# A change to a kernel

A Trainium2 kernel in raw Bass. Each change is traced through the code before it is run; then its result is given, and at the end why.

## The inputs

The reference program's inputs, by name, type and shape:

~~~text
x: float32 [4, 512, 256]
ctx_768: float32 [4, 64, 192]
L0_xattn_pre_w1: float32 [192, 256]
L0_xattn_pre_w2: float32 [256, 256]
L0_xattn_norm_w: float32 [4, 256]
L0_xattn_in_proj_w: float32 [4, 1024, 256]
L0_xattn_conv_w: float32 [4, 512, 4]
L0_xattn_conv_b: float32 [4, 512]
L0_xattn_x_proj_w: float32 [4, 48, 512]
L0_xattn_dt_proj_w: float32 [4, 512, 16]
L0_xattn_dt_proj_b: float32 [4, 512]
L0_xattn_A_log: float32 [4, 512, 16]
L0_xattn_D_param: float32 [4, 512]
L0_xattn_out_proj_w: float32 [4, 256, 512]
L0_xattn_final_norm_w: float32 [256]
L1_xattn_ln1_w: float32 [256]
L1_xattn_ln1_b: float32 [256]
L1_xattn_ln2_w: float32 [192]
L1_xattn_ln2_b: float32 [192]
L1_xattn_ln3_w: float32 [256]
L1_xattn_ln3_b: float32 [256]
L1_xattn_Wq: float32 [256, 256]
L1_xattn_Wkv: float32 [192, 512]
L1_xattn_Wproj: float32 [256, 256]
L1_xattn_bproj: float32 [256]
L1_xattn_W1: float32 [256, 1024]
L1_xattn_b1: float32 [1024]
L1_xattn_W2: float32 [1024, 256]
L1_xattn_b2: float32 [256]
~~~

## The kernel

This version passes the check below. Parts that the changes do not touch are left out, as marked.

~~~python
from contextlib import ExitStack
import concourse.bass as bass
from concourse import mybir
F32 = mybir.dt.float32
BF16 = mybir.dt.bfloat16
U32 = mybir.dt.uint32
ALU = mybir.AluOpType
ACT = mybir.ActivationFunctionType
AX_X = mybir.AxisListType.X
P = 128
B = 4
S = 512
PRE = 64
T = PRE + S
HALF = T // 2
D = 256
KD = D // P
DC = 192
KC = 2
PC = DC // KC
DI = 2 * D
ET = DI // P
NS = 16
R = D // 16
NX = R + 2 * NS
TAPS = 4
L = 4
UNITS = L * B
W = ET * T
BANK = 512
EPS = 1e-5
SMALL = 2.0 ** -6
HEADS = 16
HD = D // HEADS
GH = 8
HID = 4 * D
KH = HID // P
LN_EXP = "natural_log_exp_and_others"
SLOTS = 4
def mamba_xattn_kernel(nc, xT, ctxT, pre_w1, pre_w2, norm_w, in_w, conv_w, conv_b, x_w, dt_w, dt_b,
                       a_log, d_skip, out_w, fin_w, ln1, ln2, ln3, wq, wkv, wproj, bproj, w1, b1, w2, b2,
                       outT):
    with ExitStack() as top:
        def sb(name, shape, dt=F32, ctx=top):
            return ctx.enter_context(nc.sbuf_tensor(name, shape, dt))
        def sem(name):
            return top.enter_context(nc.semaphore(name))
        h = sb("h", [P, KD, B, T])
        ones = sb("ones", [P, P])
        ident = sb("ident", [P, P])
        mamba_layers(nc, top, h, ones, ident, xT, ctxT, pre_w1, pre_w2, norm_w, in_w, conv_w, conv_b,
# ... lines 52 to 54 left out
def mamba_layers(nc, top, h, ones, ident, xT, ctxT, pre_w1, pre_w2, norm_w, in_w, conv_w, conv_b,
                 x_w, dt_w, dt_b, a_log, d_skip, out_w):
    with ExitStack() as ctx:
        def sb(name, shape, dt=F32):
            return ctx.enter_context(nc.sbuf_tensor(name, shape, dt))
        def psum(name, shape):
            return ctx.enter_context(nc.psum_tensor(name, shape, F32))
        def sem(name):
            return top.enter_context(nc.semaphore(name))
# ... lines 64 to 67 left out
        NPA = ET * TAPS + ET + ET + KD
        par_all = sb("par_all", [P, L, NPA])
        par = sb("par", [P, NPA])
        dskip = sb("dskip", [P, L, ET])
        nega_all = sb("nega_all", [P, L, ET * NS])
        nega = sb("nega", [P, ET * NS])
        cw = lambda et, k: par[:, et * TAPS + k:et * TAPS + k + 1]
        cb = lambda et: par[:, ET * TAPS + et:ET * TAPS + et + 1]
        dtb = lambda et: par[:, ET * TAPS + ET + et:ET * TAPS + ET + et + 1]
        nw = lambda kd: par[:, ET * TAPS + 2 * ET + kd:ET * TAPS + 2 * ET + kd + 1]
        xc = [sb(f"xc{p}", [P, ET, T]) for p in range(2)]
        sz = [sb(f"sz{p}", [P, ET, T]) for p in range(2)]
        dt = [sb(f"dt{p}", [P, ET, T]) for p in range(2)]
        u = [sb(f"u{p}", [P, ET, T]) for p in range(2)]
        bcs = [sb(f"bcs{p}", [3 * 2 * NS, T], BF16) for p in range(2)]
        wexp = sb("wexp", [P, ET, T])
        ser = sb("ser", [P, ET, T])
        xn = wexp[:, 2:2 + KD, :]
        sq = ser[:, 0:KD, :]
        xraw = [wexp[:, 0, :], wexp[:, 1, :], ser[:, 2, :], ser[:, 3, :]]
        rest = ser[0:2 * NS, 0, :]
        rstd = sb("rstd", [P, T])
        xdbl = rstd[0:NX, :]
        eps = sb("eps", [P, 1])
        carrier = sb("carrier", [P, 1])
        pick = sb("pick", [3 * 2 * NS, 2 * NS], BF16)
        dA = [sb(f"dA{p}", [P, ET, T]) for p in range(3)]
        st = [sb(f"st{p}", [P, ET, T]) for p in range(SLOTS)]
        Bs = [sb(f"Bs{p}", [P, T]) for p in range(2)]
        Cs = [sb(f"Cs{p}", [P, T]) for p in range(SLOTS)]
        flat0 = st[0][:].rearrange("p e t -> p (e t)")
        flat1 = st[1][:].rearrange("p e t -> p (e t)")
        pw1 = flat0[0:PC, 0:KC * D].rearrange("p (k d) -> p k d", k=KC)
        pw2 = flat0[:, 512:512 + KD * D].rearrange("p (k d) -> p k d", k=KD)
        cT = flat1[0:PC, 0:KC * B * PRE].rearrange("p (k t) -> p k t", k=KC)
        p1 = flat1[:, 512:512 + KD * B * PRE].rearrange("p (k t) -> p k t", k=KD)
        y_ps = psum("y_ps", [P, 5 * BANK])
        bc_ps = psum("bc_ps", [P, 2, BANK])
        pj_ps = psum("pj_ps", [P, BANK])
        x_in = sem("x_in")
        pre_in = sem("pre_in")
        par_in = sem("par_in")
        wA_in = sem("wA_in")
        wO_in = sem("wO_in")
        consts = sem("consts")
        zeroed = sem("zeroed")
        pre_mm = sem("pre_mm")
        pre_act = sem("pre_act")
# ... lines 116 to 133 left out
        xdbl_ok = sem("xdbl_ok")
        part_op = sem("part_op")
        dt_mm = sem("dt_mm")
        dtx_ok = sem("dtx_ok")
        sp_act = sem("sp_act")
        sp_op = sem("sp_op")
        ser_op = sem("ser_op")
        u_ok = sem("u_ok")
        bc_mm = sem("bc_mm")
        b_ok = sem("b_ok")
        c_ok = sem("c_ok")
        dA_ok = sem("dA_ok")
        dbu_ok = sem("dbu_ok")
        scanned = sem("scanned")
        c_mul = sem("c_mul")
        y_mm = sem("y_mm")
        y_out = sem("y_out")
        y_skip = sem("y_skip")
        gated = sem("gated")
        op_mm = sem("op_mm")
        op_out = sem("op_out")
        res_ok = sem("res_ok")
        SP_ACT, SER, PART = 6, 10, 5
        PLAN = ((0, None, (0,)), (0, "ss", (0, 1)), (2, "xi", (0, 1, 2)), (3, "xi", (3, 4)), (4, "xi", (5,)), (4, "op", (0,)),
                (5, "xi", (6,)), (5, "op", (1,)), (6, "xi", (7,)), (6, "op", (2,)), (7, "z", (0,)), (7, "op", (3,)),
                (8, "z", (1, 2, 3)), (9, "z", (4, 5)), (9, "xp", (0,)), (10, "xp", (1,)), (10, "dt", (0, 1)),
                (11, "dt", (2, 3)), (11, "z", (6,)), (12, "dt", (4, 5)), (13, "z", (7,)), (13, "dt", (6, 7)))
        FIRST = [(kind, c) for kind, n in (("ss", 2), ("xi", 2 * ET), ("z", 2 * ET), ("xp", 2), ("dt", 2 * ET))
                 for c in range(n)]
        AHEAD_BANKS = 4
        plan = [[(kind, c) if kind else None for at, kind, cs in PLAN if at == n for c in cs] for n in range(NS)]
        KINDS = {"ss": (ss_mm, ln_ms, 2), "xi": (xi_mm, xraw_ok, 2 * ET), "z": (z_mm, z_copied, 2 * ET),
                 "xp": (xp_mm, xdbl_ok, 2), "dt": (dt_mm, dtx_ok, 2 * ET), "op": (op_mm, op_out, 2 * KD)}
        DA_SLOT = [n % 3 for n in range(NS - 1)] + [1]
        DA_PREV = [max(m for m in range(-NS, n) if DA_SLOT[m % NS] == DA_SLOT[n]) for n in range(NS)]
        DECAYS = [(1,), (2, 3)] + [(n + 2,) for n in range(2, NS - 2)] + [(), (NS,)]
        CONVS = (3, 4, 6, 7)
        LAG = 2
        hs = lambda half: slice(HALF * half, HALF * half + HALF)
        def chunks(i, ahead):
            has_op = not (isinstance(i, int) and i < 1)
            return [[m if m and (has_op if m[0] == "op" else ahead) else None for m in step] for step in plan]
        def pj(i, m):
            rows = NX if m[0] == "xp" else P
            if isinstance(i, int) and i < 0:
                lo = FIRST.index(m) % AHEAD_BANKS * BANK
                return y_ps[0:rows, lo:lo + HALF]
            return pj_ps[0:rows, 0:HALF]
        def of_unit(i, m):
            return i - 1 if m[0] == "op" else i + 1
        def made(i, m):
            return KINDS[m[0]][0], KINDS[m[0]][2] * of_unit(i, m) + m[1] + 1
        def emptied(i, m):
            return KINDS[m[0]][1], KINDS[m[0]][2] * of_unit(i, m) + m[1] + 1
        def over_units(eng, unit):
            unit(0, 0, True)
            with eng.Fori(0, (UNITS - 2) // 2) as j:
                unit(2 * j + 1, 1, True)
                unit(2 * j + 2, 0, True)
            unit(UNITS - 1, (UNITS - 1) % 2, False)
# ... lines 194 to 205 left out
            def load_a(l):
                sp.dma_start(w_in[:], in_w[l].rearrange("(k p) e -> p k e", p=P)).then_inc(wA_in, 16)
                sp.dma_start(w_x[:], x_w[l].rearrange("(k p) e -> p k e", p=P)).then_inc(wA_in, 16)
                sp.dma_start(w_dt[2 * NS:NX, :], dt_w[l]).then_inc(wA_in, 16)
            def load_o(l):
                sp.dma_start(w_out[:], out_w[l].rearrange("(k p) e -> p k e", p=P)).then_inc(wO_in, 16)
# ... lines 212 to 222 left out
        def _(pool):
# ... lines 224 to 233 left out
            def gate(m, p):
                pool.wait_ge(y_skip, m + 1)
                pool.wait_ge(sz_ok, m + 1)
                nc.gpsimd.tensor_tensor(xc[p][:], dt[p][:], sz[p][:], ALU.mult).then_inc(gated, 1)
            def residual(m, p):
                pool.wait_ge(op_out, 2 * KD * (m + 1))
                t = h[:, :, m % B, :]
                nc.gpsimd.tensor_tensor(t, t, dt[p][:, 0:KD, :], ALU.add).then_inc(res_ok, 1)
            def scaled_input(k, p, g):
                e = slice(2 * g, 2 * g + 2)
                pool.wait_ge(sp_op, 2 * k + g + 1)
                nc.gpsimd.tensor_tensor(u[p][:, e, :], dt[p][:, e, :], xc[p][:, e, :],
                                        ALU.mult).then_inc(u_ok, 1)
            def unit(i, p, ahead):
                q = 1 - p
                before = not (isinstance(i, int) and i == 0)
                for n in range(NS):
                    s = n % SLOTS
                    if ahead and n in (14, 15):
                        scaled_input(i + 1, q, n - 14)
                    pool.wait_ge(c_ok, NS * i + n + 1)
                    pool.wait_ge(scanned, NS * i + n + 1)
                    nc.gpsimd.tensor_tensor(st[s][:], st[s][:], Cs[s][:].unsqueeze(1).broadcast_to([P, ET, T]),
                                            ALU.mult).then_inc(c_mul, 1)
                    if before and n == 3:
                        gate(i - 1, q)
                    if before and n == 9:
                        residual(i - 1, q)
# ... lines 262 to 268 left out
        def _(pe):
            def chunk(i, q, m, before):
                kind, c = m
                half, et = c % 2, c // 2
                o = pj(i, m)
                if before:
                    pe.wait_ge(*emptied(*before))
                if kind == "ss":
                    if c == 0:
                        pe.wait_ge(squares, i + 2)
                    pairs = [(ones[:], sq[:, kd, hs(half)]) for kd in range(KD)]
                elif kind in ("xi", "z"):
                    if m == ("xi", 0):
                        pe.wait_ge(xn_ok, i + 2)
                        pe.wait_ge(wA_in, 48 * ((i + 1) // B + 1))
                    col = (et + (ET if kind == "z" else 0)) * P
                    pairs = [(w_in[:, kd, col:col + P], xn[:, kd, hs(half)]) for kd in range(KD)]
                elif kind == "xp":
                    if c == 0:
                        pe.wait_ge(xc_ok, i + 2)
                    pairs = [(w_x[:, e, :], xc[q][:, e, hs(half)]) for e in range(ET)]
                elif kind == "dt":
                    if c == 0:
                        pe.wait_ge(xdbl_ok, 2 * (i + 2))
                    pairs = [(w_dt[2 * NS:NX, et * P:et * P + P], xdbl[2 * NS:NX, hs(half)])]
                elif kind == "op":
                    if c == 0:
                        pe.wait_ge(gated, i)
                        pe.wait_ge(wO_in, 16 * ((i - 1) // B + 1))
                    pairs = [(w_out[:, e, et * P:et * P + P], xc[q][:, e, hs(half)]) for e in range(ET)]
                for n, (lhsT, rhs) in enumerate(pairs):
                    mm = nc.tensor.matmul(o, lhsT, rhs, start=n == 0, stop=n == len(pairs) - 1)
                mm.then_inc(KINDS[kind][0], 1)
            def with_before(i, ahead):
                before = (i - 1, ("dt", 2 * ET - 1))
                out = []
                for step in chunks(i, ahead):
                    out.append([])
                    for m in step:
                        out[-1].append(m and (m, before))
                        before = (i, m) if m else before
                return out
            def spread(i, p, n, which):
                if which == 0:
                    if n == 0:
                        pe.wait_ge(part_op, PART * (i + 1))
                    if not (isinstance(i, int) and i == 0 and n == 0):
                        pe.wait_ge(c_ok, NS * i + n)
# ... lines 317 to 323 left out
            def state_sum(i, n, cs):
                if n == 0 and 0 in cs:
                    if not (isinstance(i, int) and i == 0):
                        pe.wait_ge(y_out, i)
                if 0 in cs:
                    pe.wait_ge(c_mul, NS * i + n + 1)
                s = st[n % SLOTS][:].rearrange("p e t -> p (e t)")
                for c in cs:
                    lo, hi = c * BANK, min(W, (c + 1) * BANK)
                    mm = nc.tensor.matmul(y_ps[:, lo:hi], ident[:], s[:, lo:hi], start=n == 0, stop=n == NS - 1)
                if 4 in cs:
                    mm.then_inc(y_mm, 1)
            def unit(i, p, ahead):
                q = 1 - p
                steps = with_before(i, ahead)
                for n in range(NS):
                    todo = [(lambda m=m: chunk(i, q, *m)) if m else (lambda: None) for m in steps[n]]
                    todo += [lambda: None] * (3 - len(todo))
                    go = n < NS - 1 or ahead
                    nxt = (i, p, n + 1) if n < NS - 1 else (i + 1, q, 0)
                    old = (i, n - LAG) if n >= LAG else (i - 1, n - LAG + NS)
                    have = n >= LAG or not (isinstance(i, int) and i == 0)
                    todo[0]()
                    if go:
                        spread(*nxt, 1)
                    if have:
                        state_sum(*old, (0, 1, 2))
                    todo[1]()
                    if have:
                        state_sum(*old, (3, 4))
                    if n < NS - 2 or ahead:
                        spread(*((i, p, n + 2) if n < NS - 2 else (i + 1, q, n + 2 - NS)), 0)
                    todo[2]()
            pe.wait_ge(pre_in, 48)
            for m in range(KD):
                for k in range(KC):
                    mm = nc.tensor.matmul(y_ps[:, m * BANK:m * BANK + B * PRE], pw1[:, k, m * P:m * P + P],
                                          cT[:, k, :], start=k == 0, stop=k == KC - 1)
                mm.then_inc(pre_mm, 1)
            pe.wait_ge(pre_act, KD)
            for m in range(KD):
                for k in range(KD):
                    mm = nc.tensor.matmul(y_ps[:, (2 + m) * BANK:(2 + m) * BANK + B * PRE],
                                          pw2[:, k, m * P:m * P + P], p1[:, k, :],
                                          start=k == 0, stop=k == KD - 1)
                mm.then_inc(pre_mm, 1)
            pe.wait_ge(zeroed, 5)
            pe.wait_ge(consts, 6)
            for n, m in enumerate(FIRST):
                chunk(-1, 0, m, (-1, FIRST[n - AHEAD_BANKS]) if n >= AHEAD_BANKS else None)
            spread(0, 0, 0, 0)
            spread(0, 0, 0, 1)
            spread(0, 0, 1, 0)
            over_units(pe, unit)
            for n in range(NS - LAG, NS):
                state_sum(UNITS - 1, n, range(5))
            for c in range(2 * KD):
                chunk(UNITS, (UNITS - 1) % 2, ("op", c),
                      (UNITS, ("op", c - 1)) if c else (UNITS - 1, ("op", 2 * KD - 1)))
        @block.scalar
        def _(act):
            def take_chunk(i, q, m):
                kind, c = m
                half, et = c % 2, c // 2
                k = i + 1
                src = pj(i, m)
                func, bias = ACT.Copy, 0.0
                act.wait_ge(*made(i, m))
                if kind == "ss":
                    if c == 0 and not (isinstance(k, int) and k == 0):
                        act.wait_ge(xn_ok, k)
                    dst, func, bias = rstd[:, hs(half)], ACT.Ln, eps[:, 0:1]
                elif kind == "xi":
                    dst = xraw[et][:, hs(half)]
                elif kind == "z":
                    if c == 0 and not (isinstance(k, int) and k < 2):
                        act.wait_ge(gated, k - 1)
                    dst = sz[q][:, et, hs(half)]
                elif kind == "xp":
                    if c == 0 and not (isinstance(k, int) and k == 0):
                        act.wait_ge(part_op, PART * k)
                        act.wait_ge(dt_mm, 2 * ET * k)
                    dst = xdbl[:, hs(half)]
                elif kind == "dt":
                    if c == 0:
                        act.wait_ge(xc_ok, k + 1)
                    dst, func, bias = u[q][:, et, hs(half)], ACT.Identity, dtb(et)
                elif kind == "op":
                    dst = dt[q][:, et, hs(half)]
                nc.scalar.activation(dst, src, func, bias=bias).then_inc(KINDS[kind][1], 1)
            def take_y(m, p):
                act.wait_ge(y_mm, NS * (m + 1))
                act.wait_ge(dA_ok, NS * (m + 1))
                nc.scalar.activation(dt[p][:].rearrange("p e t -> p (e t)"), y_ps[:, 0:W],
                                     ACT.Copy).then_inc(y_out, 1)
            def square(k, bsel):
                if not (isinstance(k, int) and k < 2):
                    act.wait_ge(scanned, NS * (k - 2) + 6)
                if not (isinstance(k, int) and k == 0):
                    act.wait_ge(sp_op, 2 * k)
                nc.scalar.activation(sq, h[:, :, bsel, :], ACT.Square).then_inc(squares, 1)
            def finish_rstd(k):
                act.wait_ge(ln_ms, 2 * k + 2)
                nc.scalar.activation(rstd[:], rstd[:], ACT.Exp, scale=-0.5).then_inc(rstd_ok, 1)
            def silu_z(k, p):
                act.wait_ge(z_copied, 2 * ET * k + 2 * ET)
                nc.scalar.activation(sz[p][:], sz[p][:], ACT.Silu).then_inc(sz_ok, 1)
                nc.scalar.preload_act_table_set(LN_EXP)
            def silu_xc(k, p):
                act.wait_ge(conv_op, TAPS * ET * (k + 1))
                if not (isinstance(k, int) and k < 2):
                    act.wait_ge(op_mm, 2 * KD * (k - 1))
                nc.scalar.activation(xc[p][:], u[p][:], ACT.Silu).then_inc(xc_ok, 1)
                nc.scalar.preload_act_table_set(LN_EXP)
            def softplus(k, p, g):
                e = slice(2 * g, 2 * g + 2)
                act.wait_ge(dtx_ok, 2 * ET * k + ET * (g + 1))
                if g == 1:
                    act.wait_ge(z_mm, 2 * ET * (k + 1))
                else:
                    if not (isinstance(k, int) and k < 2):
                        act.wait_ge(res_ok, k - 1)
                nc.scalar.activation(wexp[:, e, :], u[p][:, e, :], ACT.Abs).then_inc(sp_act, 1)
                act.wait_ge(sp_act, SP_ACT * k + 3 * g + 1)
                nc.scalar.activation(wexp[:, e, :], wexp[:, e, :], ACT.Exp, scale=-1.0).then_inc(sp_act, 1)
                act.wait_ge(sp_act, SP_ACT * k + 3 * g + 2)
                nc.scalar.activation(dt[p][:, e, :], wexp[:, e, :], ACT.Ln, bias=1.0).then_inc(sp_act, 1)
            def decay(i, p, n, ets):
                if 0 in ets:
                    if n == 0:
                        act.wait_ge(sp_op, 2 * (i + 1))
                        if not (isinstance(i, int) and i == 0):
                            act.wait_ge(dA_ok, NS * i)
                        layer = i // B
                        nc.scalar.activation(nega[:], nega_all[:, layer, :], ACT.Copy).then_inc(nega_cur, 1)
                        act.wait_ge(nega_cur, i + 1)
                    if not (isinstance(i, int) and i == 0 and DA_PREV[n] < 0):
                        act.wait_ge(scanned, NS * i + DA_PREV[n] + 1)
                for et in ets:
                    a = nc.scalar.activation(dA[DA_SLOT[n]][:, et, 1:T], dt[p][:, et, 1:T], ACT.Exp,
                                             scale=nega[:, et * NS + n:et * NS + n + 1])
                if ET - 1 in ets:
                    a.then_inc(dA_ok, 1)
            def take_row(i, n, which):
                act.wait_ge(bc_mm, 2 * (NS * i + n) + which + 1)
                if which == 0:
                    if not (isinstance(i, int) and i == 0 and n < 2):
                        act.wait_ge(dbu_ok, NS * i + n - 1)
                    dst, ok = Bs[n % 2], b_ok
                else:
                    if not (isinstance(i, int) and i == 0 and n < SLOTS):
                        act.wait_ge(c_mul, NS * i + n - SLOTS + 1)
                    dst, ok = Cs[n % SLOTS], c_ok
                nc.scalar.activation(dst[:].rearrange("p (a c) -> p a c", a=2), bc_ps[:, :, 0:HALF],
                                     ACT.Copy).then_inc(ok, 1)
            def after_step(k, p, n):
                if n == 0:
                    finish_rstd(k)
                elif n == 8:
                    silu_xc(k, p)
                elif n == 11:
                    softplus(k, p, 0)
                elif n == 13:
                    softplus(k, p, 1)
                elif n == 14:
                    silu_z(k, p)
            def unit(i, p, ahead):
                q = 1 - p
                steps = chunks(i, ahead)
                for n in range(NS):
                    nxt = (i, p, n + 1) if n < NS - 1 else (i + 1, q, 0)
                    go = n < NS - 1 or ahead
                    if n == 0 and ahead:
                        square(i + 1, (i + 1) % B)
                    todo = [(lambda m=m: take_chunk(i, q, m)) if m else (lambda: None) for m in steps[n]]
                    todo += [lambda: None] * (3 - len(todo))
                    if n == LAG and not (isinstance(i, int) and i == 0):
                        take_y(i - 1, q)
                    ahd = [(i, p, m) if m < NS else (i + 1, q, 0) for m in DECAYS[n] if m < NS or ahead]
                    for m in ahd[:1]:
                        decay(*m, (0,))
                    todo[0]()
                    if go:
                        take_row(nxt[0], nxt[2], 1)
                    for m in ahd[:1]:
                        decay(*m, (1, 2))
                    todo[1]()
                    for m in ahd[:1]:
                        decay(*m, (3,))
                    if n < NS - 2 or ahead:
                        take_row(*((i, n + 2) if n < NS - 2 else (i + 1, n + 2 - NS)), 0)
                    todo[2]()
                    for m in ahd[1:]:
                        decay(*m, range(ET))
                    if ahead:
                        after_step(i + 1, q, n)
            for m in range(KD):
                act.wait_ge(pre_mm, m + 1)
                nc.scalar.activation(p1[:, m, :], y_ps[:, m * BANK:m * BANK + B * PRE],
                                     ACT.Silu).then_inc(pre_act, 1)
            nc.scalar.preload_act_table_set(LN_EXP)
            act.wait_ge(par_in, 96)
            nc.scalar.activation(nega_all[:], nega_all[:], ACT.Exp).then_inc(a_exp, 1)
            act.wait_ge(h_pre, KD)
            act.wait_ge(x_in, 32)
            act.wait_ge(zeroed, 5)
            square(0, 0)
            for m in FIRST:
                if m == ("xi", 0):
                    finish_rstd(0)
                elif m == ("xp", 0):
                    silu_xc(0, 0)
                elif m == ("dt", 4):
                    softplus(0, 0, 0)
                take_chunk(-1, 0, m)
            softplus(0, 0, 1)
            act.wait_ge(a_neg, 1)
            take_row(0, 0, 0)
            decay(0, 0, 0, (0, 1, 2, 3))
            take_row(0, 0, 1)
            take_row(0, 1, 0)
            silu_z(0, 0)
            over_units(act, unit)
            take_y(UNITS - 1, (UNITS - 1) % 2)
# ... lines 548 to 550 left out
        def _(dve):
            def copy_params(k):
                if not (isinstance(k, int) and k == 0):
                    dve.wait_ge(dtx_ok, 2 * ET * k)
                nc.vector.tensor_copy(par[:], par_all[:, k // B, :]).then_inc(par_cur, 1)
                dve.wait_ge(par_cur, k + 1)
            def norm(k):
                dve.wait_ge(rstd_ok, k + 1)
                for kd in range(KD):
                    a = nc.vector.scalar_tensor_tensor(out=xn[:, kd, :], in0=h[:, kd, k % B, :], scalar=nw(kd),
                                                       in1=rstd[:], op0=ALU.mult, op1=ALU.mult)
                a.then_inc(xn_ok, 1)
            def skip(m, p):
                dve.wait_ge(y_out, m + 1)
                for et in range(ET):
                    a = nc.vector.scalar_tensor_tensor(out=dt[p][:, et, :], in0=xc[p][:, et, :],
                                                       scalar=dskip[:, m // B, et:et + 1],
                                                       in1=dt[p][:, et, :], op0=ALU.mult, op1=ALU.add)
                a.then_inc(y_skip, 1)
            def conv(k, p, et):
                if et == 0 and not (isinstance(k, int) and k < 2):
                    dve.wait_ge(dbu_ok, NS * (k - 1))
                dve.wait_ge(xraw_ok, 2 * (ET * k + et) + 2)
                base = TAPS * (ET * k + et)
                nc.vector.tensor_scalar(u[p][:, et, :], xraw[et], cw(et, TAPS - 1), cb(et),
                                        ALU.mult, ALU.add).then_inc(conv_op, 1)
                for j in range(1, TAPS):
                    dve.wait_ge(conv_op, base + j)
                    o = u[p][:, et, j:T]
                    nc.vector.scalar_tensor_tensor(out=o, in0=xraw[et][:, 0:T - j],
                                                   scalar=cw(et, TAPS - 1 - j), in1=o,
                                                   op0=ALU.mult, op1=ALU.add).then_inc(conv_op, 1)
            def split(k, p):
                n = 2 * NS
                dve.wait_ge(xdbl_ok, 2 * k + 2)
                if not (isinstance(k, int) and k < 2):
                    dve.wait_ge(c_ok, NS * (k - 1))
                part = [bcs[p][n * j:n * j + n, :] for j in range(3)]
                src = xdbl[0:n, :]
                for j in range(3):
                    nc.vector.tensor_copy(part[j], src).then_inc(part_op, 1)
                    dve.wait_ge(part_op, PART * k + 2 * j + 1)
                    if j < 2:
                        nc.vector.tensor_tensor(rest, src, part[j], ALU.subtract).then_inc(part_op, 1)
                        dve.wait_ge(part_op, PART * k + 2 * j + 2)
                        src = rest
            def softplus(k, p, g, ops):
                e = slice(2 * g, 2 * g + 2)
                w, s, l, x = wexp[:, e, :], ser[:, e, :], dt[p][:, e, :], u[p][:, e, :]
                if 0 in ops:
                    dve.wait_ge(sp_act, SP_ACT * k + 3 * g + 3)
                    nc.vector.tensor_scalar(s, w, 1.0 / 3.0, -0.5, ALU.mult, ALU.add).then_inc(ser_op, 1)
                if 1 in ops:
                    dve.wait_ge(ser_op, SER * k + 5 * g + 1)
                    nc.vector.tensor_tensor(s, s, w, ALU.mult).then_inc(ser_op, 1)
                if 2 in ops:
                    dve.wait_ge(ser_op, SER * k + 5 * g + 2)
                    nc.vector.scalar_tensor_tensor(out=s, in0=s, scalar=1.0, in1=w, op0=ALU.add,
                                                   op1=ALU.mult).then_inc(ser_op, 1)
                if 3 in ops:
                    dve.wait_ge(ser_op, SER * k + 5 * g + 3)
                    nc.vector.tensor_scalar(w, w, SMALL, None, ALU.is_lt).then_inc(ser_op, 1)
                if 4 in ops:
                    dve.wait_ge(ser_op, SER * k + 5 * g + 4)
                    nc.vector.memset(carrier[:], 0.0)
                    nc.vector.copy_predicated(l, w.bitcast(U32), s).then_inc(ser_op, 1)
                if 5 in ops:
                    dve.wait_ge(ser_op, SER * k + 5 * g + 5)
                    nc.vector.scalar_tensor_tensor(out=l, in0=x, scalar=0.0, in1=l, op0=ALU.max,
                                                   op1=ALU.add).then_inc(sp_op, 1)
            def unit(i, p, ahead):
                q = 1 - p
                first = isinstance(i, int) and i == 0
                for n in range(NS):
                    s = n % SLOTS
                    dve.wait_ge(b_ok, NS * i + n + 1)
                    if n == 0:
                        dve.wait_ge(u_ok, 2 * (i + 1))
                    if not (first and n < SLOTS):
                        dve.wait_ge(y_mm, NS * i + n - SLOTS + 1)
                    nc.vector.tensor_tensor(st[s][:], u[p][:], Bs[n % 2][:].unsqueeze(1).broadcast_to([P, ET, T]),
                                            ALU.mult).then_inc(dbu_ok, 1)
                    if n == 0:
                        if ahead:
                            copy_params(i + 1)
                    dve.wait_ge(dA_ok, NS * i + n + 1)
                    dve.wait_ge(dbu_ok, NS * i + n + 1)
                    f = st[s][:].rearrange("p e t -> p (e t)")
                    nc.vector.tensor_tensor_scan(f, dA[DA_SLOT[n]][:].rearrange("p e t -> p (e t)"), f, 0.0,
                                                 ALU.mult, ALU.add).then_inc(scanned, 1)
                    if n == 2 and not first:
                        skip(i - 1, q)
                    if ahead:
                        if n == 1:
                            norm(i + 1)
                        if n in CONVS:
                            conv(i + 1, q, CONVS.index(n))
                        if n == 11:
                            split(i + 1, q)
                        for g, ops in {13: ((0, range(6)),),
                                       14: ((1, range(6)),)}.get(n, ()):
                            softplus(i + 1, q, g, ops)
            nc.vector.memset(ones[:], 1.0 / D).then_inc(zeroed, 1)
            nc.vector.memset(dA[0][:, :, 0:1], 0.0).then_inc(zeroed, 1)
            nc.vector.memset(dA[1][:, :, 0:1], 0.0).then_inc(zeroed, 1)
            nc.vector.memset(dA[2][:, :, 0:1], 0.0).then_inc(zeroed, 1)
            nc.vector.memset(eps[:], EPS).then_inc(zeroed, 1)
            dve.wait_ge(zeroed, 5)
            for m in range(KD):
                dve.wait_ge(pre_mm, KD + m + 1)
                nc.vector.tensor_copy(h[:, m, :, 0:PRE],
                                      y_ps[:, (2 + m) * BANK:(2 + m) * BANK + B * PRE].rearrange(
                                          "p (b t) -> p b t", b=B)).then_inc(h_pre, 1)
            dve.wait_ge(a_exp, 1)
            nc.vector.tensor_scalar(nega_all[:], nega_all[:], -1.0, None, ALU.mult).then_inc(a_neg, 1)
            dve.wait_ge(par_in, 96)
            dve.wait_ge(x_in, 32)
            copy_params(0)
            norm(0)
            for et in range(ET):
                conv(0, 0, et)
            split(0, 0)
            softplus(0, 0, 0, range(6))
            softplus(0, 0, 1, range(6))
            over_units(dve, unit)
            skip(UNITS - 1, (UNITS - 1) % 2)
def attention_block(nc, top, h, ones, ident, ctxT, fin_w, ln1, ln2, ln3, wq, wkv, wproj, bproj,
                    w1, b1, w2, b2, outT):
    with ExitStack() as ctx:
        def sb(name, shape, dt=F32):
            return ctx.enter_context(nc.sbuf_tensor(name, shape, dt))
        def psum(name, shape):
            return ctx.enter_context(nc.psum_tensor(name, shape, F32))
        def sem(name):
            return top.enter_context(nc.semaphore(name))
        CT = B * PRE
        QT = S // P
        G = D // P
        PAIRS = HEADS // 2
        PG = GH // 2
        SCALE = HD ** -0.5
        wq_s = sb("wq_s", [P, KD, D])
# ... lines 693 to 739 left out
        zeroed = sem("l1_zeroed")
# ... lines 741 to 763 left out
        USES = ([("ms", "act"), ("mean1", "dve"), ("var1", "act")] + [(f"q{m}", "act") for m in range(G)]
                + [(f"o{g}", "act") for g in range(G)] + [(f"p{m}", "dve") for m in range(KD)]
                + [("mean3", "dve"), ("var3", "act"), ("pad", None)])
        MLP = KH + KD
        NAMES = [u for u, _ in USES]
        N_USES = len(USES) - 1
        N_ACT = sum(e == "act" for _, e in USES)
        N_DVE = sum(e == "dve" for _, e in USES)
        assert len(USES) % 2 == 0
        def v_ps(b):
            t = (sc[:].rearrange("p h k -> p (h k)"), tp[:].rearrange("p j t -> p (j t)"))[b // 2]
            return t[:, b % 2 * BANK:b % 2 * BANK + D]
        def bank(use):
            return pj[NAMES.index(use) % 2]
        def taken(b, use):
            at = NAMES.index(use)
            who = USES[at][1]
            n = sum(e == who for _, e in USES[:at + 1])
            return (by_act, N_ACT * b + n) if who == "act" else (by_dve, N_DVE * b + n)
        def before(use):
            at = NAMES.index(use) - 2
            ago = 0 if at >= 0 else 1
            at %= len(USES)
            if USES[at][1] is None:
                at -= 2
            return NAMES[at], ago
        def filled(b, use):
            return N_USES * b + NAMES.index(use) + 1
# ... lines 792 to 839 left out
        def _(pe):
            def begin(b, use):
                prev, ago = before(use)
                if not (ago and isinstance(b, int) and b == 0):
                    pe.wait_ge(*taken(b - ago, prev))
            def project(b, use, pairs, cols=S):
                begin(b, use)
                for n, (lhsT, rhs) in enumerate(pairs):
                    mm = nc.tensor.matmul(bank(use)[:, 0:cols], lhsT, rhs, start=n == 0, stop=n == len(pairs) - 1)
                mm.then_inc(pj_mm, 1)
            pe.wait_ge(c_in, 48)
            pe.wait_ge(zeroed, 2)
            for k in range(KC):
                mm = nc.tensor.matmul(pj[0][:, 0:CT], ones_c[:], cT[:, k, :], start=k == 0, stop=k == KC - 1)
# ... lines 854 to 873 left out
            def mean_of(t):
                return [(ones[:], t[:, k, :]) for k in range(KD)]
            def scores(b, t):
                if not (isinstance(b, int) and b == 0 and t == 0):
                    pe.wait_ge(shifted, QT * b + t)
                for g in range(G):
                    mm = nc.tensor.matmul(sc[:, g * GH:(g + 1) * GH, :].rearrange("p h k -> p (h k)"),
                                          qT[:, g, t * P:t * P + P], kblk[:, g].rearrange("p h k -> p (h k)"),
                                          start=True, stop=True)
                mm.then_inc(sc_mm, 1)
            def turn(b, t):
                pe.wait_ge(att_ok, QT * b + t + 1)
                pe.wait_ge(aT_ok, QT * b + t)
                e = ex[t % 2][:].rearrange("p (j two) k -> p j (two k)", two=2)
                for j in range(PAIRS):
                    mm = nc.tensor.transpose(tp[:, j, :], e[:, j, :], ident[:])
                mm.then_inc(tp_mm, 1)
            def hidden(m, *js):
                for j in js:
                    if j == 0:
                        pe.wait_ge(xn_ok, 2 * (m + 1))
                    elif j >= 2:
                        pe.wait_ge(mlp_out, MLP * m + j - 1)
                    for k in range(KD):
                        mm = nc.tensor.matmul(mj[j % 2][:], w1_s[:, k, j * P:j * P + P], xn3[:, k, :],
                                              start=k == 0, stop=k == KD - 1)
                    mm.then_inc(mlp_mm, 1)
            def result(m, j):
                pe.wait_ge(mlp_out, MLP * m + KH + j - 1)
                for k in range(KH):
                    if j == 0 and k in (0, KH // 2):
                        pe.wait_ge(gelu_ok, 2 * m + (1 if k == 0 else 2))
                    mm = nc.tensor.matmul(mj[j % 2][:], w2_s[:, k, j * P:j * P + P], hT[:, k, :],
                                          start=k == 0, stop=k == KH - 1)
                mm.then_inc(mlp_mm, 1)
# ... lines 909 to 955 left out
        def _(act):
            def rstd(b, use, nth):
                act.wait_ge(pj_mm, filled(b, use))
                act.wait_ge(xh_ok, 3 * b + nth)
                nc.scalar.activation(rs[:], bank(use)[:], ACT.Ln, bias=eps[:, 0:1]).then_inc(by_act, 1)
                act.wait_ge(*taken(b, use))
                nc.scalar.activation(rs[:], rs[:], ACT.Exp, scale=-0.5).then_inc(rs_ok, 1)
            def shift(b, nth, ln, dst):
                act.wait_ge(xh_ok, 3 * b + nth)
                for k in range(KD):
                    a = nc.scalar.activation(dst[:, k, :], xm[:, k, :], ACT.Identity,
                                             bias=ln[:, KD + k:KD + k + 1])
                a.then_inc(xn_ok, 1)
            nc.scalar.preload_act_table_set(LN_EXP)
            act.wait_ge(c_dve, 1)
            nc.scalar.activation(cq[:], cT[:], ACT.Square).then_inc(c_act, 1)
            act.wait_ge(c_mm, 2)
            nc.scalar.activation(crs[:], pj[1][0:PC, 0:CT], ACT.Ln, bias=eps[0:PC, 0:1]).then_inc(c_act, 1)
            act.wait_ge(c_act, 2)
            nc.scalar.activation(crs[:], crs[:], ACT.Exp, scale=-0.5).then_inc(c_act, 1)
            act.wait_ge(c_dve, 2)
            for k in range(KC):
                nc.scalar.activation(cT[:, k, :], cT[:, k, :], ACT.Identity,
                                     bias=ln2_s[:, KC + k:KC + k + 1]).then_inc(c_act, 1)
            for g in range(G):
                act.wait_ge(c_mm, 3 + g)
# ... lines 982 to 988 left out
            def gelu(m):
                half = KH // 2
                for n in range(2):
                    act.wait_ge(mlp_out, MLP * m + half * (n + 1))
                    e = hT[:, half * n:half * n + half, :]
                    nc.scalar.activation(e, e, ACT.Gelu).then_inc(gelu_ok, 1)
                nc.scalar.preload_act_table_set(LN_EXP)
            def sequence(b, mlp):
                nc.scalar.activation(sq[:], h[:, :, b, PRE:T], ACT.Square).then_inc(sq_ok, 1)
                rstd(b, "ms", 0)
                act.wait_ge(*taken(b, "mean1"))
                nc.scalar.activation(sq[:], xm[:], ACT.Square).then_inc(sq_ok, 1)
                rstd(b, "var1", 1)
                shift(b, 2, ln1_s, xn)
# ... lines 1003 to 1007 left out
                for t in range(QT):
                    act.wait_ge(shifted, QT * b + t + 1)
                    nc.scalar.activation(ex[t % 2][:], ex[t % 2][:], ACT.Exp, scale=SCALE).then_inc(ex_ok, 1)
                    if t:
                        unload(b, t - 1)
# ... lines 1013 to 1016 left out
                act.wait_ge(*taken(b, "mean3"))
                nc.scalar.activation(sq[:], xm[:], ACT.Square).then_inc(sq_ok, 1)
                rstd(b, "var3", 2)
                if mlp:
                    act.wait_ge(mlp_mm, MLP * b)
                shift(b, 3, ln3_s, xn3)
            def unload(b, t):
                act.wait_ge(tp_mm, QT * b + t + 1)
                nc.scalar.activation(aT[:, :, t * P:t * P + P], tp[:], ACT.Copy).then_inc(aT_ok, 1)
# ... lines 1026 to 1030 left out
        def _(dve):
            nc.vector.memset(ones_c[:], 1.0 / DC).then_inc(zeroed, 1)
            nc.vector.memset(res[:], 0.0).then_inc(stored, 16 * KD)
            nc.vector.memset(eps[:], EPS).then_inc(zeroed, 1)
            dve.wait_ge(c_mm, 1)
            nc.vector.tensor_tensor(cT[:], cT[:], pj[0][0:PC, 0:CT].unsqueeze(1).broadcast_to([PC, KC, CT]),
# ... lines 1037 to 1043 left out
            dve.wait_ge(w_in, 128)
            def scale(b, nth, src, dst, w):
                dve.wait_ge(rs_ok, 3 * b + nth + 1)
                for k in range(KD):
                    a = nc.vector.scalar_tensor_tensor(out=dst(k), in0=src(k), scalar=w[:, k:k + 1], in1=rs[:],
                                                       op0=ALU.mult, op1=ALU.mult)
                return a
            def centre(b, use, src):
                dve.wait_ge(pj_mm, filled(b, use))
                m = bank(use)[:].unsqueeze(1).broadcast_to([P, KD, S])
                nc.vector.tensor_tensor(xm[:], src[:], m, ALU.subtract).then_inc(by_dve, 1)
            def hidden_out(m, *js):
                for j in js:
                    dve.wait_ge(mlp_mm, MLP * m + j + 1)
                    nc.vector.tensor_scalar(hT[:, j, :], mj[j % 2][:], b1_s[:, j:j + 1], None,
                                            ALU.add).then_inc(mlp_out, 1)
            def result_out(m, j):
                dve.wait_ge(mlp_mm, MLP * m + KH + j + 1)
                dve.wait_ge(stored, 16 * KD * (m + 1))
                nc.vector.scalar_tensor_tensor(out=res[:, j, :], in0=mj[j % 2][:], scalar=b2_s[:, j:j + 1],
                                               in1=xr[:, j, :], op0=ALU.add, op1=ALU.add).then_inc(mlp_out, 1)
            def softmax_shift(b, t):
                p = t % 2
                dve.wait_ge(sc_mm, QT * b + t + 1)
                nc.vector.tensor_reduce(mx[p][:], sc[:], AX_X, ALU.max).then_inc(mx_ok, 1)
                dve.wait_ge(mx_ok, QT * b + t + 1)
                if t >= 2:
                    dve.wait_ge(tp_mm, QT * b + t - 1)
                nc.vector.tensor_tensor(ex[p][:], sc[:], mx[p][:].unsqueeze(2).broadcast_to([P, HEADS, PRE]),
                                        ALU.subtract).then_inc(shifted, 1)
            def sequence(b, mlp):
                beside = (lambda f, *js: f(b - 1, *js)) if mlp else (lambda f, *js: None)
                beside(hidden_out, 0)
                scale(b, 0, lambda k: h[:, k, b, PRE:T], lambda k: x1[:, k, :], fin_s).then_inc(xh_ok, 1)
                beside(hidden_out, 1)
                dve.wait_ge(xh_ok, 3 * b + 1)
                centre(b, "mean1", x1)
                beside(hidden_out, 2, 3)
                dve.wait_ge(*taken(b, "mean1"))
                scale(b, 1, lambda k: xm[:, k, :], lambda k: xm[:, k, :], ln1_s).then_inc(xh_ok, 1)
                beside(hidden_out, 4, 5, 6, 7)
                softmax_shift(b, 0)
# ... lines 1086 to 1094 left out
                for m in range(KD):
# ... lines 1096 to 1098 left out
                    nc.vector.scalar_tensor_tensor(out=xr[:, m, :], in0=bank(f"p{m}")[:], scalar=bp_s[:, m:m + 1],
                                                   in1=x1[:, m, :], op0=ALU.add, op1=ALU.add).then_inc(by_dve, 1)
                dve.wait_ge(*taken(b, "p1"))
                centre(b, "mean3", xr)
                dve.wait_ge(*taken(b, "mean3"))
                scale(b, 2, lambda k: xm[:, k, :], lambda k: xm[:, k, :], ln3_s).then_inc(xh_ok, 1)
            def normalise(b, t):
                p = t % 2
                dve.wait_ge(ex_ok, QT * b + t + 1)
                nc.vector.tensor_reduce(den[p][:], ex[p][:], AX_X, ALU.add).then_inc(den_ok, 1)
                dve.wait_ge(den_ok, QT * b + t + 1)
                nc.vector.reciprocal(den[p][:], den[p][:]).then_inc(rden_ok, 1)
                dve.wait_ge(rden_ok, QT * b + t + 1)
                nc.vector.tensor_tensor(ex[p][:], ex[p][:], den[p][:].unsqueeze(2).broadcast_to([P, HEADS, PRE]),
                                        ALU.mult).then_inc(att_ok, 1)
            sequence(0, False)
            with dve.Fori(1, B) as b:
# ... lines 1116 to 1119 left out
def kernel(**a):
# ... lines 1121 to 1126 left out
    def columns(v, p=P):
        return np.moveaxis(v.reshape(*v.shape[:-1], -1, p), -1, 0).reshape(p, -1)
    def per_channel(v):
        return v.reshape(L, ET, P, -1).transpose(2, 0, 1, 3).reshape(P, -1)
# ... lines 1131 to 1151 left out
    args = {n: nc.dram_tensor(n + "_dram", v.shape, mybir.dt.from_np(v.dtype), kind="ExternalInput").ap()
            for n, v in arrays.items()}
    outT = nc.dram_tensor("outT_dram", (KD, B, P, S), F32, kind="ExternalOutput").ap()
# ... lines 1155 to 1159 left out
~~~

## The check

Each version is built for the chip and then run in the instruction-level simulator with its race detector on. The run must end, and the outputs must be finite and agree with the reference within bounds. A version can fail by a data race, a semaphore race, a deadlock, NaN or inf, wrong values, a read of memory that it has not written, or a refusal by the build. The simulator fills memory that was never written with NaN and refuses most reads of bytes that still belong to an earlier tile.

## Change 1, to the kernel above

~~~diff
--- before.py
+++ after.py
@@ -30,6 +30,9 @@
 BANK = 512
 EPS = 1e-5
 SMALL = 2.0 ** -6
+SQ_SCALE = 3.0 ** -0.5
+SQ_BIAS = -(3.0 ** 0.5) / 4
+SQ_REST = 13.0 / 16
 HEADS = 16
 HD = D // HEADS
 GH = 8
@@ -85,10 +88,11 @@
         xn = wexp[:, 2:2 + KD, :]
         sq = ser[:, 0:KD, :]
         xraw = [wexp[:, 0, :], wexp[:, 1, :], ser[:, 2, :], ser[:, 3, :]]
-        rest = ser[0:2 * NS, 0, :]
+        rest = ser[0:2 * NS, 3, :]
         rstd = sb("rstd", [P, T])
         xdbl = rstd[0:NX, :]
         eps = sb("eps", [P, 1])
+        sq_bias = sb("sq_bias", [P, 1])
         carrier = sb("carrier", [P, 1])
         pick = sb("pick", [3 * 2 * NS, 2 * NS], BF16)
         dA = [sb(f"dA{p}", [P, ET, T]) for p in range(3)]
@@ -153,7 +157,7 @@
         op_mm = sem("op_mm")
         op_out = sem("op_out")
         res_ok = sem("res_ok")
-        SP_ACT, SER, PART = 6, 10, 5
+        SP_ACT, SER, PART = 8, 6, 5
         PLAN = ((0, None, (0,)), (0, "ss", (0, 1)), (2, "xi", (0, 1, 2)), (3, "xi", (3, 4)), (4, "xi", (5,)), (4, "op", (0,)),
                 (5, "xi", (6,)), (5, "op", (1,)), (6, "xi", (7,)), (6, "op", (2,)), (7, "z", (0,)), (7, "op", (3,)),
                 (8, "z", (1, 2, 3)), (9, "z", (4, 5)), (9, "xp", (0,)), (10, "xp", (1,)), (10, "dt", (0, 1)),
@@ -367,7 +371,7 @@
                                           pw2[:, k, m * P:m * P + P], p1[:, k, :],
                                           start=k == 0, stop=k == KD - 1)
                 mm.then_inc(pre_mm, 1)
-            pe.wait_ge(zeroed, 5)
+            pe.wait_ge(zeroed, 6)
             pe.wait_ge(consts, 6)
             for n, m in enumerate(FIRST):
                 chunk(-1, 0, m, (-1, FIRST[n - AHEAD_BANKS]) if n >= AHEAD_BANKS else None)
@@ -437,17 +441,20 @@
                 nc.scalar.preload_act_table_set(LN_EXP)
             def softplus(k, p, g):
                 e = slice(2 * g, 2 * g + 2)
+                w = wexp[:, e, :]
                 act.wait_ge(dtx_ok, 2 * ET * k + ET * (g + 1))
                 if g == 1:
                     act.wait_ge(z_mm, 2 * ET * (k + 1))
-                else:
-                    if not (isinstance(k, int) and k < 2):
-                        act.wait_ge(res_ok, k - 1)
-                nc.scalar.activation(wexp[:, e, :], u[p][:, e, :], ACT.Abs).then_inc(sp_act, 1)
-                act.wait_ge(sp_act, SP_ACT * k + 3 * g + 1)
-                nc.scalar.activation(wexp[:, e, :], wexp[:, e, :], ACT.Exp, scale=-1.0).then_inc(sp_act, 1)
-                act.wait_ge(sp_act, SP_ACT * k + 3 * g + 2)
-                nc.scalar.activation(dt[p][:, e, :], wexp[:, e, :], ACT.Ln, bias=1.0).then_inc(sp_act, 1)
+                elif not (isinstance(k, int) and k < 2):
+                    act.wait_ge(res_ok, k - 1)
+                nc.scalar.activation(w, u[p][:, e, :], ACT.Abs).then_inc(sp_act, 1)
+                act.wait_ge(sp_act, SP_ACT * k + 4 * g + 1)
+                nc.scalar.activation(w, w, ACT.Exp, scale=-1.0).then_inc(sp_act, 1)
+                act.wait_ge(sp_act, SP_ACT * k + 4 * g + 2)
+                if g == 1:
+                    act.wait_ge(part_op, PART * (k + 1))
+                nc.scalar.activation(ser[:, e, :], w, ACT.Square, scale=SQ_SCALE, bias=sq_bias[:, 0:1]).then_inc(sp_act, 1)
+                nc.scalar.activation(dt[p][:, e, :], w, ACT.Ln, bias=1.0).then_inc(sp_act, 1)
             def decay(i, p, n, ets):
                 if 0 in ets:
                     if n == 0:
@@ -526,7 +533,7 @@
             nc.scalar.activation(nega_all[:], nega_all[:], ACT.Exp).then_inc(a_exp, 1)
             act.wait_ge(h_pre, KD)
             act.wait_ge(x_in, 32)
-            act.wait_ge(zeroed, 5)
+            act.wait_ge(zeroed, 6)
             square(0, 0)
             for m in FIRST:
                 if m == ("xi", 0):
@@ -594,30 +601,20 @@
                         nc.vector.tensor_tensor(rest, src, part[j], ALU.subtract).then_inc(part_op, 1)
                         dve.wait_ge(part_op, PART * k + 2 * j + 2)
                         src = rest
-            def softplus(k, p, g, ops):
+            def softplus(k, p, g):
                 e = slice(2 * g, 2 * g + 2)
                 w, s, l, x = wexp[:, e, :], ser[:, e, :], dt[p][:, e, :], u[p][:, e, :]
-                if 0 in ops:
-                    dve.wait_ge(sp_act, SP_ACT * k + 3 * g + 3)
-                    nc.vector.tensor_scalar(s, w, 1.0 / 3.0, -0.5, ALU.mult, ALU.add).then_inc(ser_op, 1)
-                if 1 in ops:
-                    dve.wait_ge(ser_op, SER * k + 5 * g + 1)
-                    nc.vector.tensor_tensor(s, s, w, ALU.mult).then_inc(ser_op, 1)
-                if 2 in ops:
-                    dve.wait_ge(ser_op, SER * k + 5 * g + 2)
-                    nc.vector.scalar_tensor_tensor(out=s, in0=s, scalar=1.0, in1=w, op0=ALU.add,
-                                                   op1=ALU.mult).then_inc(ser_op, 1)
-                if 3 in ops:
-                    dve.wait_ge(ser_op, SER * k + 5 * g + 3)
-                    nc.vector.tensor_scalar(w, w, SMALL, None, ALU.is_lt).then_inc(ser_op, 1)
-                if 4 in ops:
-                    dve.wait_ge(ser_op, SER * k + 5 * g + 4)
-                    nc.vector.memset(carrier[:], 0.0)
-                    nc.vector.copy_predicated(l, w.bitcast(U32), s).then_inc(ser_op, 1)
-                if 5 in ops:
-                    dve.wait_ge(ser_op, SER * k + 5 * g + 5)
-                    nc.vector.scalar_tensor_tensor(out=l, in0=x, scalar=0.0, in1=l, op0=ALU.max,
-                                                   op1=ALU.add).then_inc(sp_op, 1)
+                dve.wait_ge(sp_act, SP_ACT * k + 4 * g + 4)
+                nc.vector.scalar_tensor_tensor(out=s, in0=s, scalar=SQ_REST, in1=w, op0=ALU.add,
+                                               op1=ALU.mult).then_inc(ser_op, 1)
+                dve.wait_ge(ser_op, SER * k + 3 * g + 1)
+                nc.vector.tensor_scalar(w, w, SMALL, None, ALU.is_lt).then_inc(ser_op, 1)
+                dve.wait_ge(ser_op, SER * k + 3 * g + 2)
+                nc.vector.memset(carrier[:], 0.0)
+                nc.vector.copy_predicated(l, w.bitcast(U32), s).then_inc(ser_op, 1)
+                dve.wait_ge(ser_op, SER * k + 3 * g + 3)
+                nc.vector.scalar_tensor_tensor(out=l, in0=x, scalar=0.0, in1=l, op0=ALU.max,
+                                               op1=ALU.add).then_inc(sp_op, 1)
             def unit(i, p, ahead):
                 q = 1 - p
                 first = isinstance(i, int) and i == 0
@@ -647,15 +644,15 @@
                             conv(i + 1, q, CONVS.index(n))
                         if n == 11:
                             split(i + 1, q)
-                        for g, ops in {13: ((0, range(6)),),
-                                       14: ((1, range(6)),)}.get(n, ()):
-                            softplus(i + 1, q, g, ops)
+                        if n in (13, 14):
+                            softplus(i + 1, q, n - 13)
             nc.vector.memset(ones[:], 1.0 / D).then_inc(zeroed, 1)
             nc.vector.memset(dA[0][:, :, 0:1], 0.0).then_inc(zeroed, 1)
             nc.vector.memset(dA[1][:, :, 0:1], 0.0).then_inc(zeroed, 1)
             nc.vector.memset(dA[2][:, :, 0:1], 0.0).then_inc(zeroed, 1)
             nc.vector.memset(eps[:], EPS).then_inc(zeroed, 1)
-            dve.wait_ge(zeroed, 5)
+            nc.vector.memset(sq_bias[:], SQ_BIAS).then_inc(zeroed, 1)
+            dve.wait_ge(zeroed, 6)
             for m in range(KD):
                 dve.wait_ge(pre_mm, KD + m + 1)
                 nc.vector.tensor_copy(h[:, m, :, 0:PRE],
@@ -670,8 +667,8 @@
             for et in range(ET):
                 conv(0, 0, et)
             split(0, 0)
-            softplus(0, 0, 0, range(6))
-            softplus(0, 0, 1, range(6))
+            softplus(0, 0, 0)
+            softplus(0, 0, 1)
             over_units(dve, unit)
             skip(UNITS - 1, (UNITS - 1) % 2)
 def attention_block(nc, top, h, ones, ident, ctxT, fin_w, ln1, ln2, ln3, wq, wkv, wproj, bproj,
~~~

### Trace

1. Hunks in order.
 - Three constants: `SQ_SCALE`, `SQ_BIAS`, `SQ_REST`.
 - `rest` moves from `ser[0:2 * NS, 0, :]` to `ser[0:2 * NS, 3, :]`; new `sq_bias` [P, 1] in SBUF.
 - `SP_ACT` 6 to 8, `SER` 10 to 6.
 - `pe.wait_ge(zeroed, 6)`.
 - ACT `softplus`: a Square into `ser[:, e, :]`, a `part_op` wait for g == 1, thresholds with 4 * g.
 - `act.wait_ge(zeroed, 6)`.
 - DVE `softplus`: six ops become four plus the carrier memset; no `ops` argument.
 - DVE call sites, and a sixth `zeroed` memset.

2. Constants. The Square gives (w/√3 − √3/4)² = w²/3 − w/2 + 3/16. Adding 13/16 gives 1 − w/2 + w²/3, and times w that is w − w²/2 + w³/3. The removed code made (w/3 − 1/2)·w, plus 1, times w: the same polynomial. For w < 2^-6 the rounding is around 1e-7 relative, used only where `is_lt` selects it. The values agree.

3. Space. Per partition: `h` 18432; `xc`, `sz`, `dt`, `u` 8 × 9216 = 73728; `wexp` and `ser` 18432; `dA` 27648; `st` 36864; `rstd`, `Bs`, `Cs` 7 × 2304 = 16128; `bcs` 2304; `ones` and `ident` 1024. Sum 194560. The weight tensors are declared in left-out lines; from their uses as fp32 they would be 8192 + 768 + 2048 + 4096 = 15104. Parameters 416 + 104 + 64 + 1024 + 256 = 1864; small ones 72. Total about 211600 against about 208 KiB usable on trn2, by the Trainium skill's SBUF page. About 1,200 bytes stay free and `sq_bias` takes 4, or a few tens if padded. It fits as far as the printed uses show.

4. `sp_act`. Per group ACT increments at Abs, Exp, Square, Ln: 4, so 8 per unit, matching `SP_ACT`. For k = 0, g = 0: the Exp waits 1, the Square waits 2, DVE waits 4. For g = 1: 5, 6, DVE 8. For k = 5: bases 40 and 44, DVE 44 and 48. For k = 15: DVE 124 and 128, the final count. Could DVE's threshold be met before the Square lands? All four increments of the group come from this engine and 8k + 4g + 4 needs every one of them, so both Square and Ln are complete. The Ln reads `w`, not the Square's output, so no wait is owed between those two.

5. `ser_op`. Three increments per group, six per unit. Waits for k = 0: 1, 2, 3, then 4, 5, 6; for k = 1: 7 onward. Every read of `s` or `w` made by an earlier DVE op has its own wait. The product reads `w` before `is_lt` overwrites it, and `is_lt` waits on the product. `copy_predicated` waits 3g + 2 for the mask, the last op 3g + 3 for `l`. ACT's readings of `w` (Square and Ln) end before DVE's first op through 4g + 4.

6. Removed waits: DVE `softplus` lost only waits belonging to its removed ops. In ACT the `else: if not` became `elif not`, with the same `res_ok` condition. Nothing else goes away.

7. ACT's new write, g = 0: `ser[:, 0:2]`. Does it collide with `sq`, or with the former `rest`? `sq` is read by PE in "ss"; ACT took those chunks after `act.wait_ge(*made(i, m))`, so the reads are over. The former unit's DVE softplus read these slices; `square(k)` waited `act.wait_ge(sp_op, 2 * k)`. `rest` has left slice 0. Had it stayed, `split` could have run beside this Square; the move closes that.

8. g = 1 writes `ser[:, 2:4]`: `xraw[2]`, `xraw[3]` and `rest`. The convs read the first two; `silu_xc` waited `TAPS * ET * (k + 1)` conv_op counts, earlier on ACT. `rest` is used by `split`, whose five `part_op` increments end with the third copy, which reads `rest`. ACT waits `part_op` at `PART * (k + 1)`: 5 for k = 0, 10 for k = 1, 80 for k = 15. All reads and writes of `rest` are complete by then.

9. Does `rest` in slice 3 overwrite live data? `split` waits `xdbl_ok` at 2k + 2; those chunks need `xc`, which needs every conv of that unit, so `xraw[3]` is dead. The next writer is the following unit's "xi" on ACT, after `square` waited `sp_op` at 2 per unit. Partitions 0 to 31 are kept, so start quadrants on DVE do not change.

10. Can the new `part_op` wait deadlock? In unit i, ACT reaches it after step 13. DVE's `split(i + 1)` stands in step 11. It needs `xdbl_ok`, issued by ACT in steps 9 and 10, and `c_ok` at 16·i, from the former unit. DVE's scan 11 needs `b_ok` and `dA_ok`, issued by ACT at step 9, and `y_mm` for n = 7, which PE makes at step 9 from `c_mul` 8. Nothing there lies behind ACT's step 13. In the prologue, the g = 1 call follows the FIRST loop; `split(0, 0)` needs only `xdbl_ok` 2, taken before any "dt" chunk. DVE's `softplus(0, 0, 0)` comes after `split` and is not needed for it. No cycle.

11. `sq_bias`: written by the sixth memset, and ACT's `act.wait_ge(zeroed, 6)` precedes every softplus. PE and DVE also wait 6, matching the six increments; the left-out pool lines cannot be checked for `zeroed`. A [P, 1] bias pointer with an immediate scale is legal on ScalarE, by the Trainium skill's ScalarE page. Square already runs beside Exp and Ln in `square`, so the function is available.

12. `wexp` next use: `norm` writes `xn` on DVE in the following unit, after DVE itself waited 8k + 8, covering ACT's Square and Ln. "xi" writes slices 0 and 1 behind `sp_op`. Both are ordered.

13. Weighing: no fault emerged. The riskiest access is ACT's Square over `ser[:, 2:4]` against `rest`, closed by `act.wait_ge(part_op, PART * (k + 1))`; the g = 0 side is closed by moving `rest`. The forecast is a pass.

Verdict before the run: it passes the check (chance of passing: 92 in 100).

### Result

The version passed the check.

## Why change 1 passed

A near version failed with a data race:

~~~text
RaceCondition: Single-core race (core 0)
WRITE(ser) without proper synchronization with prior op READ(ser) which is DVE instruction #33, but this WRITE is only synchronized with DVE instructions through #28.
Prior Instruction I-3456 : DVE TensorCopy wait:S[part_op]>=4 out=[dt.bfloat16@bcs0_set+36864:[[576, 32], [1, 576]]] in=[dt.float32@ser_set:[[2304, 32], [1, 576]]]  update:S[part_op]++1
Current Instruction I-1945 : ACT Activation wait:S[sp_act]>=2 out=[dt.float32@ser_set:[[2304, 128], [1, 1152]]] in=[dt.float32@wexp_set:[[2304, 128], [1, 1152]], dt.float32@sq_bias_set:[[1, 128], [1, 1]], 0.5773502691896257, 0] func=ActivationFunctionType.Square  update:S[sp_act]++1
~~~

From that version to this one:

~~~diff
--- before.py
+++ after.py
@@ -89,5 +89,5 @@
         sq = ser[:, 0:KD, :]
         xraw = [wexp[:, 0, :], wexp[:, 1, :], ser[:, 2, :], ser[:, 3, :]]
-        rest = ser[0:2 * NS, 0, :]
+        rest = ser[0:2 * NS, 3, :]
         rstd = sb("rstd", [P, T])
         xdbl = rstd[0:NX, :]
@@ -452,4 +452,6 @@
                 nc.scalar.activation(w, w, ACT.Exp, scale=-1.0).then_inc(sp_act, 1)
                 act.wait_ge(sp_act, SP_ACT * k + 4 * g + 2)
+                if g == 1:
+                    act.wait_ge(part_op, PART * (k + 1))
                 nc.scalar.activation(ser[:, e, :], w, ACT.Square, scale=SQ_SCALE, bias=sq_bias[:, 0:1]).then_inc(sp_act, 1)
                 nc.scalar.activation(dt[p][:, e, :], w, ACT.Ln, bias=1.0).then_inc(sp_act, 1)
~~~

The place that could most easily have broken is ACT's new Square, which writes `ser[:, e, :]`, memory that DVE's `split` also uses as `rest`. Before the change DVE itself wrote that slice, after `split`, whose own `dve.wait_ge(part_op, PART * k + 2 * j + 1)` had covered the third copy. The write now comes from another engine, ACT, which DVE's own wait does not order, so it needs a semaphore wait on ACT or separate bytes.

The version uses both. `rest = ser[0:2 * NS, 3, :]` keeps slices 0 and 1, written by the g = 0 Square, clear of `split`. The g = 1 Square writes slices 2 and 3 behind `act.wait_ge(part_op, PART * (k + 1))`. The fifth `part_op` increment of a unit belongs to the third copy, the last reader of `rest`.

The near version had `rest` in slice 0 and no such wait. Its message names the pair: I-3456, the third copy of `split` (`part_op` >= 4), reads `ser` from offset 0 over 32 partitions. I-1945, the g = 0 Square of unit 0 (`sp_act` >= 2), writes 1152 elements per partition there. ACT was ordered only through DVE #28, and the read is #33.

The rule, from the message: a write needs a synchronised order after another engine's earlier read of the same bytes. The wait without the move, and the move without the wait, were not run.

On a chip. No chip run of this version is shown, and a pass in the simulator leaves that open.

The trace in hindsight. Steps 7 and 8 decided it. Step 7 even foresaw the near version's fault: "`split` could have run beside this Square".

Step 9 is false at "The next writer is the following unit's "xi" on ACT". The next writer of slice 3 after `split` is the same unit's g = 1 Square, then DVE's product. Step 8 had already ordered that Square, so the finding stands.

The recounts hold: 8 `sp_act`, 6 `ser_op` and 5 `part_op` increments per unit, six `zeroed` memsets, and 211600 bytes in step 3. Step 3 took the weight shapes from their uses, and step 11 could not see the Pool lines. The pass settles space, deadlock and `zeroed` for the build and simulator only.

To carry over. When an operation moves from one engine to another, list every other user of its output buffer, scratch aliases included. For each one, find a wait that covers its last read or write, or, as for `rest` and the g = 0 Square here, bytes that do not overlap.
